# A change to a kernel

A Trainium2 kernel in raw Bass. Each change is traced through the code before it is run; then its result is given, and at the end why.

## The inputs

From the reference program:

~~~python
kernel_name = 'mk_conv_preact_d2_conv_nhwc256_r4_dc814e'
~~~

The reference program's inputs, by name, type and shape:

~~~text
x: float32 [32, 32, 32, 64]
L0_conv_q: float32 [2, 16]
L0_conv_Wk: float32 [64, 32]
L0_conv_Wv: float32 [64, 32]
L0_conv_Wmlp: float32 [32, 4]
L0_conv_alpha: float32 []
L0_conv_We: float32 [4, 3, 3, 64, 64]
L0_conv_be: float32 [4, 64]
L1_conv_t_in_w: float32 [256, 64]
L1_conv_t_conv_w: float32 [128, 4]
L1_conv_t_conv_b: float32 [128]
L1_conv_t_xproj_w: float32 [36, 128]
L1_conv_t_dt_w: float32 [128, 4]
L1_conv_t_dt_b: float32 [128]
L1_conv_t_A_log: float32 [128, 16]
L1_conv_t_D: float32 [128]
L1_conv_t_out_w: float32 [64, 128]
L1_conv_d_in_w: float32 [256, 64]
L1_conv_d_conv_w: float32 [128, 4]
L1_conv_d_conv_b: float32 [128]
L1_conv_d_xproj_w: float32 [36, 128]
L1_conv_d_dt_w: float32 [128, 4]
L1_conv_d_dt_b: float32 [128]
L1_conv_d_A_log: float32 [128, 16]
L1_conv_d_D: float32 [128]
L1_conv_d_out_w: float32 [64, 128]
~~~

## The kernel

This version passes the check below. Parts that the changes do not touch are left out, as marked.

~~~python
from contextlib import ExitStack
import concourse.bass as bass
from concourse import mybir
IMAGES, SIDE, CH = 32, 32, 64
HEADS, DIM_HEAD, EXPERTS, STEPS = 2, 16, 4, 3
PIX = SIDE * SIDE // 2
ROWS2 = SIDE // 2
# ... lines 8 to 14 stand in the diff
def build(nc, x_in, wk, q, wvT, wmlp, alpha, we, be, mamba_w, out, mid_x, mid_n):
    f32, bf16 = mybir.dt.float32, mybir.dt.bfloat16
    ACT, ALU = mybir.ActivationFunctionType, mybir.AluOpType
    X = mybir.AxisListType.X
    ctx = ExitStack()
    def sb(name, shape, dt=f32):
        return ctx.enter_context(nc.sbuf_tensor(name, shape, dt))
    def sem(name):
        return ctx.enter_context(nc.semaphore(name))
    with ctx:
# ... lines 25 to 33 stand in the diff
        wk_sb = sb("wk_sb", [128, HEADS * DIM_HEAD])
        q_sb = sb("q_sb", [128, HEADS * DIM_HEAD])
        kq = sb("kq", [128, HEADS])
# ... lines 37 to 43 stand in the diff
        w_rows = sb("w_rows", [128, 2, INNER])
        w_cols = sb("w_cols", [128, 5, INNER])
        tap_diag = [sb(f"tap_diag{m}", [128, TAPS, INNER]) for m in range(2)]
# ... lines 47 to 57 left out
        two = range(2)
# ... lines 59 to 74 left out
        wdt_products = sem("wdt_products")
        diag_ready = sem("diag_ready")
        taps_spread = sem("taps_spread")
# ... lines 78 to 92 stand in the diff
            halves = (wi_rows, wi_rows) if m == 0 else wi_cols
            mamba_loads += [(wc[m][:], w["conv"]), (wd[m][:], w["d"]),
                            (halves[0][0:CH, :], w["in"]), (halves[1][CH:128, :], w["in"]),
# ... lines 96 to 98 left out
        norm_rows = nc.dram_tensor("norm_rows", (IMAGES, 128, ROWS2 * WIDE), f32, kind="Internal").ap()
        with ExitStack() as memory:
            s1 = stage1(nc, ctx, memory, x_in, mid_x, norm_rows, dict(
                neg_swap=neg_swap, both_par=both_par, pick=pick, spread=spread, route=route, ones=ones,
                group_mean=group_mean, tie=tie, gain=gain, we=we_sb, be=be_sb,
                first_loaded=(first_loaded, FIRST), experts_loaded=(experts_loaded, EXPERT),
                mamba_ready=mamba_ready, const_built=const_built, route_ready=route_ready))
        memory = ctx.enter_context(ExitStack())
# ... lines 107 to 109 left out
        p_conv = s1["p_conv"]
        def load_mamba(sp):
            for dst, src in mamba_loads:
                sp.dma_start(dst, src).then_inc(mamba_loaded, 16)
# ... lines 114 to 117 left out
        def prepare_vector(dve, part):
# ... lines 119 to 125 left out
            elif part == 2:
                dve.wait_ge(taps_spread, 1)
                for pair in range(2):
                    for half in range(2):
                        rows, k = slice(CH * half, CH * half + CH), TAPS - 1 - 2 * pair - half
                        nc.vector.tensor_tensor(w_rows[rows, pair, :], wi_rows[rows, 0:INNER],
                                                p_conv[2][rows, INNER * k:INNER * k + INNER], ALU.mult)
            else:
                dve.wait_ge(taps_spread, 2)
                for n, half, k in ((0, 0, 3), (1, 0, 1), (1, 1, 2), (2, 1, 0), (3, 1, 3), (3, 0, 2), (4, 1, 1), (4, 0, 0)):
                    rows = slice(CH * half, CH * half + CH)
# ... lines 137 to 175 left out
        def _(pool):
            def place(ap, fill, base, pattern, count):
                nc.gpsimd.affine_select(out=ap, in_=ap, compare_op=ALU.not_equal, fill=fill, base=base,
                                        pattern=pattern, channel_multiplier=1).then_inc(const_built, 1)
                pool.wait_ge(const_built, count)
            pool.wait_ge(const_memset, 1)
            n = 0
            for off in (0, 1, 64, 65):
                n += 1
                place(group_mean[:].rearrange("p (a g k) -> p a g k", a=2, k=2), 0.25, -off,
                      [[0, 2], [-2, 32], [0, 2]], n)
            pool.wait_ge(const_memset, 5)
            place(ident[:], 1.0, 0, [[-1, 128]], n + 1)
# ... lines 189 to 196 stand in the diff
        @block.vector
        def _(dve):
            nc.vector.memset(group_mean[:], 0.0).then_inc(const_memset, 1)
            nc.vector.memset(ident[:], 0.0).then_inc(const_memset, 1)
            nc.vector.memset(neg_swap[:], 0.0).then_inc(const_memset, 1)
            nc.vector.memset(pick[:], 0.0).then_inc(const_memset, 1)
            nc.vector.memset(spread[:], 0.0).then_inc(const_memset, 1)
# ... lines 204 to 212 stand in the diff
            dve.wait_ge(dve_chain, 2)
            for e in range(1, EXPERTS):
                nc.vector.memset(tie[:, e, 0:e], 1.0).then_inc(dve_chain, 1)
# ... lines 216 to 219 left out
            nc.vector.tensor_tensor(wk_sb[:], wk_sb[:], q_sb[:], ALU.mult).then_inc(dve_chain, 1)
            dve.wait_ge(dve_chain, 7)
            nc.vector.reduce_sum(kq[:], wk_sb[:].rearrange("p (n d) -> p n d", n=HEADS), X).then_inc(dve_chain, 1)
            dve.wait_ge(dve_chain, 8)
            for par in range(2):
# ... lines 225 to 240 stand in the diff
            dve.wait_ge(gain_act, 3)
            nc.vector.tensor_tensor(gain[:, 3:4], gain[:, 1:2], gain[:, 2:3], ALU.add).then_inc(dve_chain, 1)
# ... lines 243 to 248 left out
        def _(act):
            nc.scalar.preload_act_table_set("natural_log_exp_and_others")
            for dst, src in first_loads:
                act.dma_start(dst, src).then_inc(first_loaded, 16)
            for dst, src in expert_loads:
                act.dma_start(dst, src).then_inc(experts_loaded, 16)
            act.wait_ge(first_loaded, FIRST)
            nc.scalar.activation(gain[:, 1:2], gain[:, 0:1], ACT.Abs).then_inc(gain_act, 1)
            act.wait_ge(gain_act, 1)
            nc.scalar.activation(gain[:, 1:2], gain[:, 1:2], ACT.Exp, scale=-1.0).then_inc(gain_act, 1)
            act.wait_ge(gain_act, 2)
            nc.scalar.activation(gain[:, 1:2], gain[:, 1:2], ACT.Ln, bias=1.0).then_inc(gain_act, 1)
# ... lines 261 to 287 left out
def stage1(nc, ctx, memory, x_in, mid_x, norm_rows, c):
    f32 = mybir.dt.float32
    ACT, ALU = mybir.ActivationFunctionType, mybir.AluOpType
# ... lines 291 to 317 stand in the diff
    map_scratch = nc.dram_tensor("map_scratch", (2 * TEAM, PIX), f32, kind="Internal").ap()
    stats = sb("stats", [128, TEAM, 6])
    moments = sb("moments", [128, TEAM, 2])
    gn = sb("gn", [128, 10, TEAM])
    hold = sb("hold", [128, 1])
    top = sb("top", [128, 1])
    neg_top = sb("neg_top", [R, 1])
    parts = sb("parts", [128, 2])
    r = sb("r", [R, 1])
    kmap = sb("kmap", [R, 1])
    ratio = sb("ratio", [R, 1])
    ratios = sb("ratios", [R, TEAM * EXPERTS])
# ... lines 330 to 337 left out
    bias_e = sb("bias_e", [128, TEAM, EXPERTS])
    bias = [sb(f"bias_{g}", [128, TEAM]) for g in two]
    allowed = [sb(f"allowed_{g}", [128, TEAM, EXPERTS]) for g in two]
    penalty = [sb(f"penalty_{g}", [128, TEAM, EXPERTS]) for g in two]
# ... lines 342 to 349 stand in the diff
    x_loaded = [sem(f"s1_x_loaded{g}") for g in two]
    stored = [sem(f"s1_stored{g}") for g in two]
    gn_mean_in = sem("s1_gn_mean_in")
    gn_mean = sem("s1_gn_mean")
    gn_var_in = sem("s1_gn_var_in")
    gn_var = sem("s1_gn_var")
    gn_v = sem("s1_gn_v")
# ... lines 357 to 361 left out
    x_step = sem("s1_x_step")
    x1_ready = sem("s1_x1_ready")
    score_done = sem("s1_score_done")
    top_ready = sem("s1_top_ready")
    swap_done = sem("s1_swap_done")
    neg_top_ready = sem("s1_neg_top_ready")
    exp_done = sem("s1_exp_done")
    parts_ready = sem("s1_parts_ready")
    sum_done = sem("s1_sum_done")
    ratios_ready = sem("s1_ratios_ready")
    logit_done = sem("s1_logit_done")
    mod_w_ready = sem("s1_mod_w_ready")
    modul_done = sem("s1_modul_done")
    map_ready = sem("s1_map_ready")
# ... lines 376 to 382 left out
    w_ready = sem("s1_w_ready")
    padded_ready = sem("s1_padded_ready")
    shifted_ready = sem("s1_shifted_ready")
    conv_done = sem("s1_conv_done")
# ... lines 387 to 393 stand in the diff
    def each_phase(eng, slot):
        for i in range(BODIES):
            for k in range(PHASES):
# ... lines 397 to 416 left out
    def store_x(sp, g, body=BODIES - 1):
        sp.wait_ge(x1_ready, 8 * body + 4 * g + 4)
        for a in team:
            sp.dma_start(mid_x[2 * TEAM * body + TEAM * g + a], x1[g][a][:]).then_inc(stored[g], 16)
    def store_norm(sp, g, body=BODIES - 1):
        sp.wait_ge(x_out, 2 * body + g + 1)
        for a in team:
            sp.dma_start(norm_rows[2 * TEAM * body + TEAM * g + a],
                         xn[g][a][:].rearrange("p j w -> p (j w)")).then_inc(stored[g], 16)
    def sync_program(sp):
        def fetch(body, g):
            for a in team:
                sp.dma_start(x1[g][a][:], x_in[2 * TEAM * body + TEAM * g + a]).then_inc(x_loaded[g], 16)
        def spread_map(P):
            sp.wait_ge(map_ready, P + 1)
            sp.dma_start(map_scratch[:], map_rows[:]).then_inc(map_stored, 16)
            ge(sp, padded_ready, 4 * P)
            sp.wait_ge(map_stored, 16 * P + 16)
            for h in two:
                rows = map_scratch[TEAM * h:TEAM * h + TEAM].rearrange("a n -> (a n)")
                sp.dma_start(map_all[CH * h:CH * h + CH, :, :].rearrange("p a n -> p (a n)"),
                             rows.partition_broadcast(CH)).then_inc(map_loaded, 16)
# ... lines 439 to 446 left out
                sp.wait_ge(stored[k - 2], 32 * TEAM * i)
                fetch(i, k - 2)
# ... lines 449 to 461 stand in the diff
        bank = p_conv[a]
        pe.wait_ge(w_ready, 4 * P + a + 1)
        pe.wait_ge(padded_ready, 4 * P + a + 1)
        if k:
            conv_taken(pe, i, k - 1, a)
        elif i:
# ... lines 468 to 483 stand in the diff
        if a == 2:
            group_mean(pe, 4 * BODIES - 2)
        conv_anti(pe, BODIES - 1, PHASES - 1, a)
        if a == 2:
            group_var(pe, 4 * BODIES - 2)
    def last_norm(pe):
# ... lines 490 to 507 stand in the diff
        def total(P):
            pe.wait_ge(parts_ready, P + 1)
# ... lines 510 to 516 stand in the diff
            nc.tensor.matmul(p_modul[:], mod_w[:], attn[:], start=True, stop=True).then_inc(modul_done, 1)
        def slot(i, k, before, after):
            norm = norm_in_phase(i, k, before, after)
            P = i * PHASES + k
            last = (i, k - 1) if k else (i - 1, PHASES - 1)
# ... lines 522 to 533 stand in the diff
                prepare(pe, 0)
            total(P)
            if norm:
# ... lines 537 to 543 left out
            if runs_conv:
                for a in (2, 3):
                    conv_main(pe, *last, a)
# ... lines 547 to 564 stand in the diff
        nc.scalar.activation(gn[:, 4, :], gn[:, 3, :], ACT.Ln).then_inc(gn_ln, 1)
        act.wait_ge(gn_ln, n + 1)
        nc.scalar.activation(gn[:, 5, :], gn[:, 4, :], ACT.Exp, scale=-0.5).then_inc(gn_rs, 1)
    def norm_apply(act, n, kind, pair):
        act.wait_ge(gn_scale, n + 1)
        for a in team:
            src, dst = ((fresh[pair][a][:], xc[pair][a][:]) if kind == "in" else
# ... lines 572 to 586 stand in the diff
        norm_apply(act, 4 * BODIES - 2 + g, "out", g)
    def scalar_program(act, prepare):
        def step_out(i, k, a):
            g = k % 2
            act.wait_ge(conv_done, 4 * (i * PHASES + k) + a + 1)
            nc.scalar.activation(xc[g][a][:], p_conv[a][:], ACT.Identity,
                                 bias=bias[g][:, a:a + 1]).then_inc(x_step, 1)
        def scale_experts(P, a):
            ge(act, w_ready, 4 * P + a - 1)
            b = a % 2
            nc.scalar.mul(mix0[b][:], c["we"][:, 0, :], wsel[:, a, 0:1]).then_inc(scaled, 1)
        def slot(i, k, before, after):
            P, g = i * PHASES + k, k % 2
            norm = norm_in_phase(i, k, before, after)
# ... lines 601 to 612 stand in the diff
                step_out(i, k - 1, 1)
            act.wait_ge(modul_done, P + 1)
            ge(act, map_stored, 16 * P)
            nc.scalar.activation(map_rows[:], p_modul[0:2 * TEAM, :], ACT.Identity, bias=1.0).then_inc(map_ready, 1)
# ... lines 617 to 622 stand in the diff
            if norm:
                norm_apply(act, *norm)
            if steps:
                step_out(i, k - 1, 2)
            scale_experts(P, 2)
# ... lines 628 to 638 stand in the diff
        each_phase(act, slot)
    def gpsimd_program(pool):
        for g in two:
            for a in team:
                nc.gpsimd.memset(padded[g][a][:, :, 0:1], 0.0).then_inc(zeroed, 1)
                nc.gpsimd.memset(padded[g][a][:, :, SIDE + 1:], 0.0).then_inc(zeroed, 1)
                nc.gpsimd.memset(xn[g][a][:, :, 0:PAD], 0.0).then_inc(zeroed, 1)
        def slot(i, k, before, after):
            P, g = i * PHASES + k, k % 2
            pool.wait_ge(map_loaded, 32 * P + 32)
            for a in team:
                ge(pool, conv_done, 4 * (P - 2) + a + 1)
                nc.gpsimd.tensor_tensor(padded[g][a][:, :, 1:SIDE + 1],
                                        map_all[:, a, :].rearrange("p (j w) -> p j w", j=ROWS2),
                                        xc[g][a][:].rearrange("p (j w) -> p j w", j=ROWS2),
                                        ALU.mult).then_inc(padded_ready, 1)
        each_phase(pool, slot)
    n_links = [0]
    def chain(dve, ins):
        n_links[0] += 1
        ins.then_inc(link, 1)
        dve.wait_ge(link, n_links[0])
    def norm_moments(dve, src):
# ... lines 662 to 665 left out
        for a in team:
            ag = nc.vector.bn_aggr(moments[:, a, :], stats[:, a, :])
        ag.then_inc(gn_mean_in, 1)
    def norm_variance_in(dve, n, free=None):
# ... lines 670 to 682 stand in the diff
            chain(dve, nc.vector.tensor_tensor(gn[:, 6, :], gn[:, src_r, :], gn[:, src_r, :], ALU.mult))
            chain(dve, nc.vector.tensor_tensor(gn[:, 6, :], gn[:, 6, :], gn[:, 3, :], ALU.mult))
            chain(dve, nc.vector.tensor_scalar(gn[:, 6, :], gn[:, 6, :], -0.5, 1.5, ALU.mult, ALU.add))
            chain(dve, nc.vector.tensor_tensor(gn[:, dst_r, :], gn[:, 6, :], gn[:, src_r, :], ALU.mult))
        nc.vector.scalar_tensor_tensor(gn[:, 7, :], gn[:, 0, :], -1.0, gn[:, 9, :],
                                       ALU.mult, ALU.mult).then_inc(gn_scale, 1)
    def step_last(dve, i, g, some):
        k = 2 * (STEPS - 1) + g
        dve.wait_ge(x_loaded[g], 16 * TEAM * i + 16 * TEAM)
        for a in some:
            dve.wait_ge(conv_done, 4 * (i * PHASES + k) + a + 1)
            nc.vector.scalar_tensor_tensor(x1[g][a][:], p_conv[a][:], bias[g][:, a:a + 1], x1[g][a][:],
                                           ALU.add, ALU.add).then_inc(x1_ready, 1)
    def x1_complete(dve, i, g):
        dve.wait_ge(x1_ready, 8 * i + 4 * g + 4)
    def mix_first(dve, P, g, a):
        dve.wait_ge(scaled, 4 * P + a + 1)
        nc.vector.scalar_tensor_tensor(mix0[a % 2][:], c["we"][:, 1, :], wsel[:, a, 1:2], mix0[a % 2][:],
                                       ALU.mult, ALU.add).then_inc(mix_ready, 1)
    def mix_second(dve, P, g, a):
        dve.wait_ge(mix_ready, 8 * P + (1, 2, 5, 6)[a])
        nc.vector.scalar_tensor_tensor(mix0[a % 2][:], c["we"][:, 2, :], wsel[:, a, 2:3], mix0[a % 2][:],
                                       ALU.mult, ALU.add).then_inc(mix_ready, 1)
# ... lines 706 to 725 stand in the diff
            norm_moments(dve, x1[0])
            norm_variance_in(dve, n - 1, (x_out, 2 * BODIES - 2))
# ... lines 728 to 738 left out
    def vector_program(dve, prepare):
        def slot(i, k, before, after):
# ... lines 741 to 747 left out
            norm = norm_in_phase(i, k, before, after)
            if norm:
                number, kind, pair = norm
                body = i + 1 if k == PHASES - 1 else i
                src = fresh[pair] if kind == "in" else x1[pair]
# ... lines 753 to 759 left out
            if t == 0:
                nc.vector.memset(allowed[g][:], 1.0)
                chain(dve, nc.vector.memset(penalty[g][:], 0.0))
            if norm:
                if kind == "in":
# ... lines 765 to 777 stand in the diff
                                                     allowed[1 - g][:, :, 0:3], ALU.is_gt, ALU.mult))
                chain(dve, nc.vector.tensor_scalar(penalty[1 - g][:], allowed[1 - g][:], -1.0, 1e9, ALU.add, ALU.mult))
            if norm:
                norm_variance_in(dve, number, free)
            if P == 0:
# ... lines 783 to 801 stand in the diff
            dve.wait_ge(logit_done, P + 1)
            chain(dve, nc.vector.tensor_tensor(logit[:], p_small[:, P_LOGIT].rearrange("p (a e) -> p a e", e=EXPERTS),
                                          allowed[g][:], ALU.mult))
# ... lines 805 to 826 left out
            nc.vector.tensor_tensor(wsel[:], chosen[:], per_image(5), ALU.mult).then_inc(wsel_ready, 1)
# ... lines 828 to 850 left out
    return dict(
# ... lines 852 to 855 left out
        p_conv=p_conv, x_norm=x_norm, conv_done=conv_done, w_ready=w_ready, padded_ready=padded_ready,
        map_ready=map_ready, map_stored=map_stored, exp_done=exp_done, parts_ready=parts_ready,
        modul_done=modul_done, x1_ready=x1_ready, stored=stored, gn_v=gn_v)
def stage2(nc, ctx, memory, mid_x, norm_rows, out, c, early, s1):
# ... lines 860 to 863 left out
    N = STATES
    HALF = SIDE // 2
    ROWS, COLS = 0, 1
    BODIES = IMAGES - 2
    DEEP = 8
    LAG = 5
    AHEAD = 4
    CHUNK = 2
    CHUNKS = N // CHUNK
# ... lines 873 to 880 left out
    def sb(name, shape, dt=f32):
        return memory.enter_context(nc.sbuf_tensor(name, shape, dt))
    def ps(name):
        return memory.enter_context(nc.psum_tensor(name, [128, 512], f32))
    def sem(name):
        return ctx.enter_context(nc.semaphore(name))
# ... lines 887 to 895 stand in the diff
    gate = early["gate"] + [sb(f"gate{n}", [128, PIX]) for n in (2, 3)]
    rows_out = sb("rows_out", [128, SIDE, ROWS2])
    gated = [sb(f"gated{b}", [128, PIX]) for b in two]
# ... lines 899 to 908 left out
    norm_loaded = [sem(f"norm_loaded{h}") for h in two]
    resid_loaded = sem("resid_loaded")
    out_stored = sem("out_stored")
    conv_done = sem("conv_done")
# ... lines 913 to 922 left out
    padded = sem("padded")
# ... lines 924 to 940 left out
    def ge(eng, s, value):
        if value > 0:
            eng.wait_ge(s, value)
    def gate_of(unit):
        m, half, image = unit
# ... lines 946 to 970 left out
    def spread_chunk(sp, u, k):
        ge(sp, read_done, PAIRS * u + k + 1 - PAIRS)
        part = bc_scratch[u % 2][CHUNK * k:CHUNK * k + CHUNK].rearrange("s j n -> (s j n)")
        sp.dma_start(bc_all[k][:].rearrange("p s j n -> p (s j n)"),
                     part.partition_broadcast(128)).then_inc(bc_loaded[k], 16)
    def spread_first(sp):
# ... lines 977 to 986 stand in the diff
        for h in two:
            ge(sp, z_done, before + h)
            rows = norm_rows[image, CH * h:CH * h + CH, :]
            sp.dma_start(norm_in[h][0:CH, :], rows).then_inc(norm_loaded[h], 16)
            sp.dma_start(norm_in[h][CH:128, 1:], rows[:, 0:SEQS * WIDE - 1]).then_inc(norm_loaded[h], 16)
# ... lines 992 to 1024 left out
    def project_conv(pe, u, unit):
        m, half, image = unit
# ... lines 1027 to 1032 left out
        if m == ROWS:
            for pair in two:
                mm = nc.tensor.matmul(p_a[:], w_rows[:, pair, :],
                                      rows_of(half)[:, :, PAD - 2 * pair:PAD - 2 * pair + SIDE],
                                      start=(pair == 0), stop=(pair == 1))
        else:
            for p, terms in ((0, ((0, 0), (1, 1), (2, 2))), (1, ((3, 0), (4, 1)))):
                for n, shift in terms:
                    mm = nc.tensor.matmul(p_a[:, 256 * p:256 * p + 256], w_cols[:, n, :],
# ... lines 1042 to 1044 left out
    def project_z(pe, u, unit):
        m, half, _ = unit
# ... lines 1047 to 1050 left out
        else:
            for p in two:
                mm = nc.tensor.matmul(p_b[:, 256 * p:256 * p + 256], wi_cols[p][:, INNER:],
# ... lines 1054 to 1081 left out
    def tensor_program(pe):
# ... lines 1083 to 1088 left out
        def project_out(u, b, unit, rows_used):
            m, half, _ = unit
# ... lines 1091 to 1203 left out
    def scalar_program(act, last_root, last_apply):
        def leave_rows(u, b, unit):
            _, half, image = unit
            rows = slice(CH * half, CH * half + CH)
# ... lines 1208 to 1213 left out
        def leave_cols(u, unit):
            _, half, image = unit
# ... lines 1216 to 1267 left out
    def gpsimd_program(pool):
        def read_states(u, b, s):
# ... lines 1270 to 1276 stand in the diff
        def make_dtx(u, b):
            pool.wait_ge(dt_ready, u + 1)
            ge(pool, dtx_copied, u - 1)
            nc.gpsimd.tensor_tensor(dtx[b][:], dt[b][:].rearrange("p q t -> p (q t)"), xconv[b][:],
                                    ALU.mult).then_inc(dtx_ready, 1)
        def make_drive(u, b, s):
            n = BY_POOL.index(s)
            pool.wait_ge(bc_loaded[s // CHUNK], 16 * u + 16)
# ... lines 1285 to 1287 left out
            nc.gpsimd.tensor_tensor(pool_drive[n][:], dtx[b][:].unsqueeze(1).broadcast_to([128, 2, PIX]),
                                    bc_all[s // CHUNK][:, :, 0, :], ALU.mult).then_inc(pool_drive_done, 1)
# ... lines 1290 to 1300 left out
        pool.wait_ge(s1["w_ready"], 96)
# ... lines 1302 to 1308 left out
    def vector_program(dve, last_norm):
# ... lines 1310 to 1316 left out
        def scan_pair(u, p):
# ... lines 1318 to 1323 left out
            at = 2 * p % DEEP
# ... lines 1325 to 1362 left out
def kernel(**inputs):
# ... lines 1364 to 1375 left out
        return np.concatenate([a, a], axis=0)
    x = np.asarray(inputs["x"]).reshape(32, 16, 2, 32, 64).transpose(0, 2, 4, 1, 3).reshape(32, 128, 512)
    wv = np.asarray(inputs["L0_conv_Wv"])
    we = np.asarray(inputs["L0_conv_We"])
    per_parity = []
# ... lines 1381 to 1388 stand in the diff
        give("in_q", np.asarray(inputs["L0_conv_q"]).reshape(32)),
        give("in_wvT", both(wv).T.reshape(2, 16, 128).transpose(1, 0, 2)),
        give("in_wmlp", np.asarray(inputs["L0_conv_Wmlp"]).reshape(2, 16, 4).transpose(1, 0, 2)),
# ... lines 1392 to 1413 left out
~~~

## The check

Each version is built for the chip and then run in the instruction-level simulator with its race detector on. The run must end, and the outputs must be finite and agree with the reference within bounds. A version can fail by a data race, a semaphore race, a deadlock, NaN or inf, wrong values, a read of memory that it has not written, or a refusal by the build. The simulator fills memory that was never written with NaN and refuses most reads of bytes that still belong to an earlier tile.

## Change 1, to the kernel above

~~~diff
--- before.py
+++ after.py
@@ -8,7 +8,7 @@
 INNER, STATES, TAPS = 128, 16, 4
 SEQS = PIX // SIDE
 UNITS = IMAGES * 4
-MAIN, ANTI = 3 * 128, 3 * 64
+MAIN, ANTI = 3 * 128, 4 * 64
 PHASES = 2 * STEPS
 PAD = TAPS - 1
 WIDE = SIDE + PAD
@@ -25,9 +25,9 @@
         ident = sb("ident", [128, 128])
         neg_swap = sb("neg_swap", [128, 128])
         both_par = sb("both_par", [128, 128])
-        pick = sb("pick", [64, 4, EXPERTS])
-        spread = sb("spread", [64, 128])
-        route = sb("route", [128, 4, 144])
+        pick = sb("pick", [128, 4, EXPERTS])
+        spread = sb("spread", [128, 128])
+        route = sb("route", [128, 2, 32])
         ones = sb("ones", [128, 128])
         group_mean = sb("group_mean", [128, 128])
         tie = sb("tie", [128, EXPERTS, EXPERTS])
@@ -37,7 +37,7 @@
         wv_sb = sb("wv_sb", [DIM_HEAD, HEADS, 128])
         wmlp_sb = sb("wmlp_sb", [DIM_HEAD, HEADS, EXPERTS])
         gain = sb("gain", [128, 4])
-        we_sb = sb("we_sb", [128, EXPERTS, 2 * MAIN])
+        we_sb = sb("we_sb", [128, EXPERTS, MAIN + ANTI])
         be_sb = sb("be_sb", [128, EXPERTS])
         wi_rows = sb("wi_rows", [128, 2 * INNER])
         wi_cols = [sb(f"wi_cols{p}", [128, 2 * INNER]) for p in range(2)]
@@ -78,15 +78,11 @@
         a_exp = sem("a_exp")
         mamba_ready = sem("mamba_ready")
         dve_chain = sem("dve_chain")
-        def anti_of(rows, half, e):
-            return we_sb[rows, e, MAIN:].rearrange("p (d c) -> p d c", d=3)[:, :, 64 * half:64 * half + 64]
         first_loads = [(wk_sb[:], wk), (q_sb[:], q.partition_broadcast(128)), (wv_sb[:], wvT), (wmlp_sb[:], wmlp),
                        (gain[:, 0:1], alpha.partition_broadcast(128))]
-        expert_loads = [(be_sb[:], be), (we_sb[:, :, 0:MAIN], we[:, :, 0:MAIN])]
-        for par in range(2):
-            rows = slice(64 * par, 64 * par + 64)
-            for e in range(EXPERTS):
-                expert_loads.append((anti_of(rows, 1 - par, e), we[rows, e, MAIN:].rearrange("p (d c) -> p d c", d=3)))
+        BOTH, ONE = MAIN + 128, MAIN + 192
+        expert_loads = [(be_sb[:], be), (we_sb[:, :, 0:BOTH], we[:, :, 0:BOTH]),
+                        (we_sb[0:64, :, ONE:], we[0:64, :, BOTH:]), (we_sb[64:128, :, BOTH:ONE], we[64:128, :, BOTH:])]
         mamba_loads = []
         for m in range(2):
             w = mamba_w[m]
@@ -189,8 +185,8 @@
             place(neg_swap[:].rearrange("p (b h i) -> p b h i", h=2, i=8), -1.0, -8, [[-16, 8], [8, 2], [-1, 8]], n + 2)
             n += 2
             for off in (0, 4):
-                place(pick[:], 1.0, -off, [[-16, 4], [-1, EXPERTS]], n + 1)
-                place(spread[:].rearrange("p (r h a) -> p r h a", r=16, h=2), 1.0, -off, [[0, 16], [-8, 2], [-16, 4]], n + 2)
+                place(pick[:], 1.0, -off, [[-32, 4], [-1, EXPERTS]], n + 1)
+                place(spread[:].rearrange("p (r h a) -> p r h a", r=16, h=2), 1.0, -off, [[0, 16], [-8, 2], [-32, 4]], n + 2)
                 n += 2
             s1["gpsimd"](pool)
             s2["gpsimd"](pool)
@@ -204,9 +200,8 @@
             nc.vector.memset(ones[:], 1.0).then_inc(const_memset, 1)
             nc.vector.memset(tie[:], 0.0).then_inc(dve_chain, 1)
             nc.vector.memset(route[:], 0.0).then_inc(dve_chain, 1)
-            for e in range(EXPERTS):
-                for par in range(2):
-                    nc.vector.memset(anti_of(slice(64 * par, 64 * par + 64), par, e), 0.0)
+            nc.vector.memset(we_sb[0:64, :, BOTH:ONE], 0.0)
+            nc.vector.memset(we_sb[64:128, :, ONE:], 0.0)
             s1["norm_first"](dve)
             nc.vector.memset(wi_cols[0][CH:128, :], 0.0)
             nc.vector.memset(wi_cols[1][0:CH, :], 0.0)
@@ -225,16 +220,14 @@
                 rows = slice(64 * par, 64 * par + 64)
                 for n in range(HEADS):
                     at = 8 * par + 4 * n
-                    nc.vector.tensor_scalar(route[rows, :, at:at + EXPERTS],
-                                            ones[rows, 0:16].rearrange("p (a e) -> p a e", e=EXPERTS),
+                    nc.vector.tensor_scalar(route[rows, 0, at:at + EXPERTS], ones[rows, 0:EXPERTS],
                                             kq[rows, n:n + 1], DIM_HEAD ** -0.5, ALU.mult, ALU.mult)
             dve.wait_ge(small_products, 2)
             for par in range(2):
                 rows = slice(64 * par, 64 * par + 64)
                 for n in range(HEADS):
-                    at = 64 + 8 * par + 4 * n
-                    copied = nc.vector.tensor_copy(route[rows, :, at:at + EXPERTS],
-                                                   p_conv[n][rows, 0:EXPERTS].unsqueeze(1).broadcast_to([64, 4, EXPERTS]))
+                    at = 8 * par + 4 * n
+                    copied = nc.vector.tensor_copy(route[rows, 1, at:at + EXPERTS], p_conv[n][rows, 0:EXPERTS])
             copied.then_inc(route_ready, 1)
             nc.vector.tensor_scalar(gain[:, 2:3], gain[:, 0:1], 0.0, None, ALU.max).then_inc(dve_chain, 1)
             dve.wait_ge(dve_chain, 9)
@@ -291,27 +284,28 @@
     X = mybir.AxisListType.X
     TEAM = 4
     BODIES = IMAGES // (2 * TEAM)
-    R = TEAM * 4 * HEADS * 2
-    ZEROS, ZEROS_DVE = 2 * TEAM * 3, 2 * TEAM * 2 + 2
+    R = 128
+    ZEROS, ZEROS_DVE = 2 * TEAM * 3, 4 * TEAM
     def sb(name, shape, dt=f32):
         return memory.enter_context(nc.sbuf_tensor(name, shape, dt))
     def sem(name):
         return ctx.enter_context(nc.semaphore(name))
     team, two = range(TEAM), range(2)
     fresh = [[sb(f"fresh_{g}{a}", [128, PIX]) for a in team] for g in two]
-    xc, padded, shifted, w_mixed, x1, xn = [], [], [], [], [], []
+    xc, padded, w_mixed, x1, xn = [], [], [], [], []
     for g in two:
         xc.append([sb(f"xc_{g}{a}", [128, PIX]) for a in team])
         padded.append([sb(f"pad_{g}{a}", [128, ROWS2, SIDE + 2]) for a in team])
-        shifted.append([sb(f"shf_{g}{a}", [128, ROWS2, SIDE + 2]) for a in team])
-        w_mixed.append([sb(f"wm_{g}{a}", [128, 2, 3, 128]) for a in team])
+        w_mixed.append([sb(f"wm_{g}{a}", [128, MAIN + ANTI]) for a in team])
         if g == 0:
-            mix0 = [sb(f"mix0_{b}", [128, 768]) for b in two]
+            mix0 = [sb(f"mix0_{b}", [128, MAIN + ANTI]) for b in two]
             map_all = sb("map_all", [128, TEAM, PIX])
-            attn_map = sb("attn_map", [128, PIX])
-            attn, map_rows = attn_map[0:R, :], attn_map[R:R + 2 * TEAM, :]
+            attn = sb("attn", [R, PIX])
             scrap = sb("scrap", [R, PIX])
             mod_w = sb("mod_w", [R, 128])
+            map_rows = sb("map_rows", [2 * TEAM, PIX])
+    above_rows = [sb(f"above_{a}", [128, ROWS2, SIDE + 2]) for a in team]
+    below_rows = [sb(f"below_{a}", [128, ROWS2, SIDE + 2]) for a in team]
     for g in two:
         x1.append([sb(f"x1_{g}{a}", [128, PIX]) for a in team])
         xn.append([sb(f"xn_{g}{a}", [128, ROWS2, WIDE]) for a in team])
@@ -342,8 +336,8 @@
     p_route = memory.enter_context(nc.psum_tensor("p_route", [128, 512], f32))
     p_conv = [memory.enter_context(nc.psum_tensor(f"p_conv{a}", [128, 512], f32)) for a in team]
     p_modul = memory.enter_context(nc.psum_tensor("p_modul", [128, 512], f32))
+    p_value = memory.enter_context(nc.psum_tensor("p_value", [128, 512], f32))
     p_small = memory.enter_context(nc.psum_tensor("p_small", [128, 512], f32))
-    p_gn = memory.enter_context(nc.psum_tensor("p_gn", [128, 512], f32))
     P_SWAP, P_SUM, P_LOGIT = slice(0, 1), slice(8, 10), slice(16, 16 + TEAM * EXPERTS)
     P_MEAN, P_VAR = slice(0, TEAM), slice(16, 16 + TEAM)
     fresh_in = [sem(f"s1_fresh{g}") for g in two]
@@ -387,7 +381,7 @@
     zeroed = sem("s1_zeroed")
     zeroed_dve = sem("s1_zeroed_dve")
     link = sem("s1_link")
-    route = c["route"][:].rearrange("p a m -> p (a m)")
+    route = c["route"]
     def ge(eng, s, value):
         if value > 0:
             eng.wait_ge(s, value)
@@ -449,13 +443,16 @@
         for g in two:
             fetch(0, g)
         each_phase(sp, slot)
-    def group_mean(pe, n):
+    def p_gn(n):
+        return p_small if n >= 4 * BODIES - 2 else p_modul
+    def group_mean(pe, n, maps=0):
         pe.wait_ge(gn_mean_in, n + 1)
-        nc.tensor.matmul(p_gn[:, P_MEAN], c["group_mean"][:], moments[:, :, 0],
+        ge(pe, map_ready, maps)
+        nc.tensor.matmul(p_gn(n)[:, P_MEAN], c["group_mean"][:], moments[:, :, 0],
                          start=True, stop=True).then_inc(gn_mean, 1)
     def group_var(pe, n):
         pe.wait_ge(gn_var_in, n + 1)
-        nc.tensor.matmul(p_gn[:, P_VAR], c["group_mean"][:], gn[:, 2, :],
+        nc.tensor.matmul(p_gn(n)[:, P_VAR], c["group_mean"][:], gn[:, 2, :],
                          start=True, stop=True).then_inc(gn_var, 1)
     def conv_main(pe, i, k, a):
         g, P = k % 2, i * PHASES + k
@@ -468,16 +465,21 @@
             conv_taken(pe, i - 1, PHASES - 1, a)
         elif a == 0:
             pe.wait_ge(c["mamba_ready"], 1)
+            pe.wait_ge(zeroed, ZEROS)
+            pe.wait_ge(zeroed_dve, ZEROS_DVE)
         for dx in range(3):
-            nc.tensor.matmul(bank[:], w_mixed[g][a][:, 0, dx, :], padded[g][a][:, :, dx:dx + SIDE],
+            nc.tensor.matmul(bank[:], w_mixed[g][a][:, 128 * dx:128 * dx + 128], padded[g][a][:, :, dx:dx + SIDE],
                              start=(dx == 0), stop=False)
     def conv_anti(pe, i, k, a):
         g, P = k % 2, i * PHASES + k
         bank = p_conv[a]
         pe.wait_ge(shifted_ready, 4 * P + a + 1)
-        for dx in range(3):
-            mm = nc.tensor.matmul(bank[:], w_mixed[g][a][:, 1, dx, :], shifted[g][a][:, :, dx:dx + SIDE],
-                                  start=False, stop=(dx == 2))
+        for n, dx in enumerate((0, 2)):
+            at = MAIN + 128 * n
+            nc.tensor.matmul(bank[0:64, :], w_mixed[g][a][:, at:at + 64], above_rows[a][:, :, dx:dx + SIDE],
+                             start=False, stop=(n == 1))
+            mm = nc.tensor.matmul(bank[64:128, :], w_mixed[g][a][:, at + 64:at + 128], below_rows[a][:, :, dx:dx + SIDE],
+                                  start=False, stop=(n == 1))
         mm.then_inc(conv_done, 1)
     def last_conv(pe, a):
         conv_main(pe, BODIES - 1, PHASES - 1, a)
@@ -490,18 +492,19 @@
         group_mean(pe, 4 * BODIES - 1)
         group_var(pe, 4 * BODIES - 1)
     def tensor_program(pe, prepare):
-        def score(i, k, a):
+        def scores(i, k):
             g, t = k % 2, k // 2
             P = i * PHASES + k
-            if a == 0:
-                ge(pe, parts_ready, P)
+            ge(pe, parts_ready, P)
             if t == 0:
                 pe.wait_ge(x_norm, 2 * i + g + 1)
-            else:
-                pe.wait_ge(x_step, 16 * i + (4 * (k - 2) + a + 1))
-            mm = nc.tensor.matmul(p_route[:], route[:, 128 * a:128 * a + 128], xc[g][a][:], start=(a == 0), stop=(a == TEAM - 1))
-            if a == TEAM - 1:
-                mm.then_inc(score_done, 1)
+            for a in team:
+                if t:
+                    pe.wait_ge(x_step, 16 * i + (4 * (k - 2) + a + 1))
+                nc.tensor.matmul(p_route[32 * a:32 * a + 32, :], route[:, 0, :], xc[g][a][:], start=True, stop=True)
+            for a in team:
+                mm = nc.tensor.matmul(p_value[32 * a:32 * a + 32, :], route[:, 1, :], xc[g][a][:], start=True, stop=True)
+            mm.then_inc(score_done, 1)
         def swap(P):
             pe.wait_ge(top_ready, P + 1)
             nc.tensor.matmul(p_small[:, P_SWAP], c["neg_swap"][:], top[:], start=True, stop=True).then_inc(swap_done, 1)
@@ -510,7 +513,7 @@
             nc.tensor.matmul(p_small[:, P_SUM], c["both_par"][:], parts[:], start=True, stop=True).then_inc(sum_done, 1)
         def logits(P):
             pe.wait_ge(ratios_ready, P + 1)
-            nc.tensor.matmul(p_small[:, P_LOGIT], c["ones"][0:R, :], ratios[:], start=True, stop=True).then_inc(logit_done, 1)
+            nc.tensor.matmul(p_small[:, P_LOGIT], c["ones"][:], ratios[:], start=True, stop=True).then_inc(logit_done, 1)
         def modulation(P):
             pe.wait_ge(mod_w_ready, P + 1)
             ge(pe, map_ready, P)
@@ -522,12 +525,12 @@
             runs_conv = k > 0 or before
             if runs_conv:
                 conv_main(pe, *last, 0)
-            score(i, k, TEAM - 1)
+            scores(i, k)
             if runs_conv:
                 conv_anti(pe, *last, 0)
             swap(P)
             if norm:
-                group_mean(pe, norm[0])
+                group_mean(pe, norm[0], P)
             if runs_conv:
                 conv_main(pe, *last, 1)
             else:
@@ -547,18 +550,11 @@
                     conv_anti(pe, *last, a)
             else:
                 prepare(pe, 2)
-            if after:
-                for a in range(TEAM - 1):
-                    score(*((i, k + 1) if k < PHASES - 1 else (i + 1, 0)), a)
         pe.wait_ge(c["const_built"], 4)
         group_mean(pe, 0)
         group_var(pe, 0)
         pe.wait_ge(c["route_ready"], 1)
-        for a in range(TEAM - 1):
-            score(0, 0, a)
         pe.wait_ge(c["const_built"], 10)
-        pe.wait_ge(zeroed, ZEROS)
-        pe.wait_ge(zeroed_dve, ZEROS_DVE)
         each_phase(pe, slot)
     def group_root(act, n):
         act.wait_ge(gn_v, n + 1)
@@ -572,15 +568,22 @@
                         (x1[pair][a][:].rearrange("p (j w) -> p j w", w=SIDE), xn[pair][a][:, :, PAD:]))
             o = nc.scalar.activation(dst, src, ACT.Identity, scale=gn[:, 9, a:a + 1], bias=gn[:, 7, a:a + 1])
         o.then_inc(x_norm if kind == "in" else x_out, 1)
-    def shift(act, P, g, a):
-        ge(act, conv_done, 4 * (P - 2) + a + 1)
-        act.wait_ge(padded_ready, 4 * P + a + 1)
-        nc.scalar.copy(shifted[g][a][0:64, 0:ROWS2 - 1, :], padded[g][a][0:64, 1:, :])
-        nc.scalar.copy(shifted[g][a][64:128, 1:ROWS2, :],
-                       padded[g][a][64:128, :ROWS2 - 1, :]).then_inc(shifted_ready, 1)
+    def shift(act, P, g, a, pieces):
+        if pieces[0] == 0:
+            ge(act, conv_done, 4 * (P - 1) + a + 1)
+            act.wait_ge(padded_ready, 4 * P + a + 1)
+        src, up, down = padded[g][a], above_rows[a], below_rows[a]
+        if 0 in pieces:
+            nc.scalar.copy(up[64:128, 1:, :], src[64:128, :ROWS2 - 1, :])
+        if 1 in pieces:
+            nc.scalar.copy(up[0:64, 1:, 0:SIDE + 1], src[64:128, :ROWS2 - 1, 1:])
+        if 2 in pieces:
+            nc.scalar.copy(down[0:64, :ROWS2 - 1, :], src[0:64, 1:, :])
+        if 3 in pieces:
+            nc.scalar.copy(down[64:128, :ROWS2 - 1, 0:SIDE + 1], src[0:64, 1:, 1:]).then_inc(shifted_ready, 1)
     def last_shifts(act):
         for a in (2, 3):
-            shift(act, BODIES * PHASES - 1, 1, a)
+            shift(act, BODIES * PHASES - 1, 1, a, range(4))
     def last_root(act, g):
         group_root(act, 4 * BODIES - 2 + g)
     def last_apply(act, g):
@@ -601,12 +604,18 @@
             steps = 1 <= k <= PHASES - 2
             act.wait_ge(neg_top_ready, P + 1)
             ge(act, modul_done, P)
-            nc.scalar.activation(attn[:], p_route[0:R, :], ACT.Exp, bias=neg_top[:],
-                                 accum_out=parts[0:R, 1:2]).then_inc(exp_done, 1)
+            nc.scalar.activation(attn[:], p_route[:], ACT.Exp, bias=neg_top[:],
+                                 accum_out=parts[:, 1:2]).then_inc(exp_done, 1)
+            if P:
+                shift(act, P - 1, 1 - g, 1, (1, 2, 3))
             if steps:
                 step_out(i, k - 1, 0)
+            if P:
+                shift(act, P - 1, 1 - g, 2, range(4))
             if norm:
                 group_root(act, norm[0])
+            if P:
+                shift(act, P - 1, 1 - g, 3, (0, 1))
             act.wait_ge(wexp_in, P + 1)
             nc.scalar.activation(prob[:], logit[:], ACT.Exp, scale=1.0 / 1.5).then_inc(wexp_done, 1)
             if steps:
@@ -617,6 +626,8 @@
             if P == 0:
                 prepare(act)
                 act.wait_ge(*c["experts_loaded"])
+            if P:
+                shift(act, P - 1, 1 - g, 3, (2, 3))
             act.wait_ge(wsel_ready, P + 1)
             scale_experts(P, 0)
             scale_experts(P, 1)
@@ -628,11 +639,8 @@
             scale_experts(P, 3)
             if steps:
                 step_out(i, k - 1, 3)
-            shift(act, P, g, 0)
-            shift(act, P, g, 1)
-            if after:
-                shift(act, P, g, 2)
-                shift(act, P, g, 3)
+            shift(act, P, g, 0, range(4))
+            shift(act, P, g, 1, (0,) if after else range(4))
         group_root(act, 0)
         norm_apply(act, 0, "in", 0)
         act.wait_ge(zeroed, ZEROS)
@@ -670,13 +678,13 @@
         dve.wait_ge(gn_mean, n + 1)
         if free:
             ge(dve, *free)
-        chain(dve, nc.vector.tensor_copy(gn[:, 0, :], p_gn[:, P_MEAN]))
+        chain(dve, nc.vector.tensor_copy(gn[:, 0, :], p_gn(n)[:, P_MEAN]))
         chain(dve, nc.vector.tensor_tensor(gn[:, 1, :], moments[:, :, 0], gn[:, 0, :], ALU.subtract))
         chain(dve, nc.vector.tensor_tensor(gn[:, 2, :], gn[:, 1, :], gn[:, 1, :], ALU.mult))
         nc.vector.tensor_tensor(gn[:, 2, :], gn[:, 2, :], moments[:, :, 1], ALU.add).then_inc(gn_var_in, 1)
     def norm_variance(dve, n):
         dve.wait_ge(gn_var, n + 1)
-        nc.vector.tensor_scalar(gn[:, 3, :], p_gn[:, P_VAR], 1e-5, None, ALU.add).then_inc(gn_v, 1)
+        nc.vector.tensor_scalar(gn[:, 3, :], p_gn(n)[:, P_VAR], 1e-5, None, ALU.add).then_inc(gn_v, 1)
     def norm_scale(dve, n):
         dve.wait_ge(gn_rs, n + 1)
         for src_r, dst_r in ((5, 8), (8, 9)):
@@ -706,20 +714,19 @@
     def mix_last(dve, P, g, a):
         dve.wait_ge(mix_ready, 8 * P + (3, 4, 7, 8)[a])
         ge(dve, conv_done, 4 * (P - 2) + a + 1)
-        nc.vector.scalar_tensor_tensor(w_mixed[g][a][:].rearrange("p m d c -> p (m d c)"), c["we"][:, 3, :],
+        nc.vector.scalar_tensor_tensor(w_mixed[g][a][:], c["we"][:, 3, :],
                                        wsel[:, a, 3:4], mix0[a % 2][:], ALU.mult, ALU.add).then_inc(w_ready, 1)
     def norm_first(dve):
-        nc.vector.memset(top[64:128, :], 0.0).then_inc(zeroed_dve, 1)
-        nc.vector.memset(parts[64:128, :], 0.0).then_inc(zeroed_dve, 1)
         dve.wait_ge(fresh_in[0], 16 * TEAM)
         norm_moments(dve, fresh[0])
         norm_variance_in(dve, 0)
         norm_variance(dve, 0)
         norm_scale(dve, 0)
-        for g in two:
-            for a in team:
-                nc.vector.memset(shifted[g][a][0:64, ROWS2 - 1, :], 0.0).then_inc(zeroed_dve, 1)
-                nc.vector.memset(shifted[g][a][64:128, 0, :], 0.0).then_inc(zeroed_dve, 1)
+        for a in team:
+            nc.vector.memset(above_rows[a][:, 0, :], 0.0).then_inc(zeroed_dve, 1)
+            nc.vector.memset(above_rows[a][0:64, 1:, SIDE + 1:], 0.0).then_inc(zeroed_dve, 1)
+            nc.vector.memset(below_rows[a][:, ROWS2 - 1, :], 0.0).then_inc(zeroed_dve, 1)
+            nc.vector.memset(below_rows[a][64:128, :ROWS2 - 1, SIDE + 1:], 0.0).then_inc(zeroed_dve, 1)
     def last_vector(dve, part):
         last, n = (BODIES - 1, 1), 4 * BODIES - 1
         if part == 0:
@@ -765,13 +772,13 @@
                     dve.wait_ge(fresh_in[pair], 16 * TEAM * body + 16 * TEAM)
                 norm_moments(dve, src)
             dve.wait_ge(score_done, P + 1)
-            nc.vector.reduce_max(top[0:R, :], p_route[0:R, :], X).then_inc(top_ready, 1)
+            nc.vector.reduce_max(top[:], p_route[:], X).then_inc(top_ready, 1)
             late(mix_first, 2, 3)
             if P == 0:
                 prepare(dve, 0)
             dve.wait_ge(swap_done, P + 1)
             dve.wait_ge(top_ready, P + 1)
-            nc.vector.scalar_tensor_tensor(neg_top[:], top[0:R, :], -1.0, p_small[0:R, P_SWAP],
+            nc.vector.scalar_tensor_tensor(neg_top[:], top[:], -1.0, p_small[:, P_SWAP],
                                            ALU.mult, ALU.min).then_inc(neg_top_ready, 1)
             if 1 <= k <= 2 * (STEPS - 1):
                 chain(dve, nc.vector.scalar_tensor_tensor(allowed[1 - g][:, :, 0:3], rank[:, :, 0:3], 0.5,
@@ -783,19 +790,19 @@
                 prepare(dve, 1)
             dve.wait_ge(exp_done, P + 1)
             nc.vector.tensor_tensor_reduce(
-                out=scrap[:], in0=p_route[64:64 + R, :], in1=attn[:], scale=1.0, scalar=0.0,
-                op0=ALU.mult, op1=ALU.add, accum_out=parts[0:R, 0:1]).then_inc(parts_ready, 1)
+                out=scrap[:], in0=p_value[:], in1=attn[:], scale=1.0, scalar=0.0,
+                op0=ALU.mult, op1=ALU.add, accum_out=parts[:, 0:1]).then_inc(parts_ready, 1)
             late(mix_second, 2, 3)
             if P == 0:
                 prepare(dve, 2)
             dve.wait_ge(sum_done, P + 1)
-            chain(dve, nc.vector.reciprocal(r[:], p_small[0:R, P_SUM][:, 1:2]))
-            chain(dve, nc.vector.tensor_tensor(ratio[:], p_small[0:R, P_SUM][:, 0:1], r[:], ALU.mult))
+            chain(dve, nc.vector.reciprocal(r[:], p_small[:, P_SUM][:, 1:2]))
+            chain(dve, nc.vector.tensor_tensor(ratio[:], p_small[:, P_SUM][:, 0:1], r[:], ALU.mult))
             nc.vector.tensor_scalar(ratios[:], c["pick"][:].rearrange("p a e -> p (a e)"), ratio[:], None, ALU.mult).then_inc(ratios_ready, 1)
             if norm:
                 norm_variance(dve, number)
             late(mix_last, 2)
-            chain(dve, nc.vector.tensor_scalar(kmap[:], r[:], float(PIX), c["gain"][0:R, 3:4], ALU.mult, ALU.mult))
+            chain(dve, nc.vector.tensor_scalar(kmap[:], r[:], float(PIX), c["gain"][:, 3:4], ALU.mult, ALU.mult))
             ge(dve, modul_done, P)
             nc.vector.tensor_scalar(mod_w[:], c["spread"][:], kmap[:], None, ALU.mult).then_inc(mod_w_ready, 1)
             late(mix_last, 3)
@@ -887,9 +894,11 @@
     two, four = range(2), range(4)
     norm_in, xconv, soft, relu, dt, dtx, bc_rows = (
         early[k] for k in ("norm_in", "xconv", "soft", "relu", "dt", "dtx", "bc_rows"))
-    bc_all = [sb(f"bc_all{k}", [128, CHUNK, 2, PIX]) for k in range(CHUNKS - 1)]
+    FREE_EARLY = 5
+    bc_all = [sb(f"bc_all{k}", [128, CHUNK, 2, PIX]) for k in range(FREE_EARLY)]
     pool_drive = [sb(f"pool_drive{b}", [128, 2, PIX]) for b in two]
     decays = sb("decays", [128, DEEP, PIX])
+    bc_all += [sb(f"bc_all{k}", [128, CHUNK, 2, PIX]) for k in range(FREE_EARLY, CHUNKS - 1)]
     state = sb("state", [128, DEEP, PIX])
     read = sb("read", [128, DEEP, PIX])
     bc_all.append(sb(f"bc_all{CHUNKS - 1}", [128, CHUNK, 2, PIX]))
@@ -977,10 +986,12 @@
         store_rows(sp, 0)
         sp.wait_ge(s1["x_norm"], 8)
         sp.wait_ge(s1["conv_done"], 92)
-        sp.wait_ge(s1["w_ready"], 96)
-        for k in range(CHUNKS - 1):
+        for k in range(FREE_EARLY):
             spread_chunk(sp, 0, k)
     def spread_rest(sp):
+        sp.wait_ge(s1["conv_done"], 96)
+        for k in range(FREE_EARLY, CHUNKS - 1):
+            spread_chunk(sp, 0, k)
         sp.wait_ge(s1["stored"][0], STORED)
         spread_chunk(sp, 0, CHUNKS - 1)
     def fetch_norm(sp, image, before):
@@ -1270,7 +1281,7 @@
             pool.wait_ge(bc_loaded[s // CHUNK], 16 * u + 16)
             ge(pool, y_added, N * u + s + 2 - DEEP)
             pool.wait_ge(scan_done, PAIRS * u + s // 2 + 1)
-            if u == 0 and s == DEEP - 2:
+            if u == 0 and s == 4:
                 pool.wait_ge(s1["stored"][0], STORED)
             nc.gpsimd.tensor_tensor(read[:, s % DEEP:s % DEEP + 2, :], state[:, s % DEEP:s % DEEP + 2, :],
                                     bc_all[s // CHUNK][:, :, 1, :], ALU.mult).then_inc(read_done, 1)
@@ -1381,8 +1392,9 @@
     for par in range(2):
         main = [we[:, par - out_par + 1] for out_par in range(2)]
         main = np.stack(main, axis=2).transpose(3, 0, 1, 2, 4).reshape(64, 4, 384)
-        anti = we[:, 2 if par == 0 else 0].transpose(2, 0, 1, 3).reshape(64, 4, 192)
-        per_parity.append(np.concatenate([main, anti], axis=2))
+        up, down = we[:, 0].transpose(2, 0, 1, 3), we[:, 2].transpose(2, 0, 1, 3)
+        anti = [up[:, :, 1], down[:, :, 0], down[:, :, 2]] if par == 0 else [up[:, :, 0], down[:, :, 1], up[:, :, 2]]
+        per_parity.append(np.concatenate([main] + anti, axis=2))
     args = [
         give("in_x", x),
         give("in_wk", both(np.asarray(inputs["L0_conv_Wk"]))),
~~~

### Trace

1. Hunks in order.
- ANTI 192→256. pick, spread and route are resized; `we_sb` and `w_mixed` become 640 wide. `expert_loads` becomes four DMAs, with two zero memsets.
- pick/spread patterns step 32 per image. route is filled as [128, 2, 32].
- R=128, ZEROS_DVE=16. `shifted` gives way to `above_rows`/`below_rows`, one set for both groups. `attn` and `map_rows` are split.
- PSUM: `p_value` is added and `p_gn` goes; its uses move to `p_modul`, or to `p_small` for n≥14.
- `conv_anti` is four matmuls. `scores` is unsplit. The `zeroed` waits move. `shift` is cut into pieces.
- Stage 2: bc_all is split 5+2+1 around pool_drive and decays; waits move; the pool guard goes from s=6 to s=4.
- Host anti weights are reordered.

2. Are the weights right? Output parity 0 uses columns MAIN..+64 and BOTH..ONE on `above_rows`. Its partitions 64:128 hold the upper row unshifted, with host `up0` at dx=0 and `up2` at dx=2. Partitions 0:64 hold it shifted by one column (`src[64:128, :ROWS2 - 1, 1:]`), with `up1` at dx=0 and zero at dx=2. Parity 1 has `down0`, `down2` on 0:64 and `down1` then zero on 64:128. Each tap occurs once. Host width is 384+192=576: the loads take 0:512, then 512:576 twice, matching ONE=576 and ANTI's end 640.

3. Is every byte of `above_rows` written? Row 0 and column 33 of 0:64 are memset; pieces 0 and 1 write the rest, 33 columns wide. `below_rows` is symmetric. Four memsets for each of four images give 16. PE takes `zeroed` 24 and `zeroed_dve` 16 in `conv_main` at i=k=a=0, before the first read. The we_sb zeros reach ACT through `wsel_ready`, from a later DVE instruction.

4. Scores: four M=32 matmuls at partitions 0, 32, 64, 96, each `start=True`. The Trainium skill gives those as legal column tiles and clears bits per bank × quadrant, so none harms another. Columns 16..31 of route are zero: score 0, exp 1, value 0, sum positive, ratio 0, with pick and spread zero there. No NaN arises. Before rewriting, PE has `parts_ready` P, and DVE's reduce had itself waited on `exp_done`, so both banks are free. const_built still ends at 10.

5. `conv_anti` writes halves of a bank that `conv_main` opened on all 128 partitions; `start=False` accumulates. The halves are disjoint column tiles under one full-K row tile. The increment sits on the last matmul, and the Trainium skill states matmuls complete in program order.

6. `p_modul` is shared with the group norm. group_mean in slot P waits `map_ready` ≥ P, so ACT has read map P-1. DVE reads mean, then variance, before its mod_w instruction; modulation(P) waits `mod_w_ready` P+1. So its write follows both reads. At n=14 and 15 the results go to p_small: DVE's logit read for P=23 comes before the moments that release group_mean(14). There are eight banks: route, four conv, modul, value, small. p_small now stands where p_gn stood. p_value takes p_small's old place, and its final read is earlier in the phase than the old p_small logit read.

7. Can the shared shift buffers be overwritten early? Piece 0 waits `conv_done` 4(P-1)+a+1, after P-1's last read. P=1, a=0 waits 1, which slot 1's conv_anti gives. Is there a cycle? PE in slot P needs shift(P-1,0), from the previous slot's end. Image 1's remaining pieces follow exp(P), which of slot P's PE work needs only scores and swap, both ahead of conv_anti 1 on PE. Image 2 waits 4(P-2)+3, already met. Image 3's last pieces follow map(P), which needs modulation and not conv 3; the `for a in (2, 3)` block comes after that part of the slot. At P=23 `after` is false, so image 1 is complete in the slot and `last_shifts` does 2 and 3. padded is rewritten at P+2 only after conv P, hence after its shift.

8. Stage 2 overlay, bytes from the start of stage 1: fresh to 16384, xc0 24576, pad0 33280, wm0 43520, mix0 48640, map_all 56832, attn to map_rows 63488, xc1 71680, pad1 80384, wm1 90624, above 99328, below 108032, x1_0 116224, xn_0 125184, x1_1 133376. Does stage 2 start at 0 with bc_all? In the old layout read's s=6 began at 110592 and x1_0 at 111104, which fits the old guard.
- bc_all0–4 end at 40960, inside wm0: conv_done 92 and x_norm 8 suffice, so dropping w_ready 96 is harmless there.
- pool_drive, to 49152, covers wm0's tail and mix0: pool has w_ready 96, and bc_loaded carries conv_done 92.
- decays, to 65536, covers map_all, attn, scrap, mod_w, map_rows and 2 KiB of xc1. ACT has padded_ready 96, which implies the map DMAs, and modul_done 24.
- bc_all5–6, to 81920, touch xc1, pad1, wm1: conv_done 96.
- state, to 98304: DVE waited for the last convs in step_last.
- read: s=4 spans 106496–110592 and is the first to reach x1_0 at 108032, which is the new guard. s=2 ends at 106496.
- bc_all7, to 122880, lies in x1_0/xn_0: stored[0].

9. gate2/gate3 follow. gate3, 124928–126976, now crosses from xn_0 into x1_1 at 125184, where formerly both were in xn_0. Its writers and waits are left out. gated lay in x1_1 before as well, so some guard on stored[1] must exist for it. Whether gate3's writer is behind it cannot be read. This stays open.

10. Space: route and we_sb lose 2048 bytes each, w_mixed 4096, mix0 1024; map_rows adds 2048; above plus below equals the old shifted. Allocation shrinks. Each DVE instruction has at most one PSUM tensor input.

11. Nothing printed leads to a failure. The riskiest new accesses are the bc_all prefetch without w_ready, closed by wm0 ending at 43520 above 40960, and gate3 over x1_1, whose guard is not printed. A pass is forecast; a data race in the stage 2 overlay is the main alternative.

Verdict before the run: it passes the check (chance of passing: 72 in 100).

### Result

The version passed the check.

## Why change 1 passed

A near version failed with a data race:

~~~text
PsumBankConflict: PSUM bank conflict (core 0): DVE READ(p_small) and the earlier PE WRITE(p_small) both use PSUM bank 7, partitions 0-31, and nothing orders them: the earlier instruction is PE instruction #14 and engine DVE is only synchronized with PE instructions through #13.
Prior Instruction I-28785 :  PE Matmult wait:S[s1_gn_mean_in]>=2 out=[dt.float32@p_small_set+64:[[512, 128], [1, 4]]] in=[dt.float32@moments_set:[[8, 128], [2, 4]], dt.float32@group_mean_set:[[128, 128], [1, 128]]] start_tensor_calc=True stop_tensor_calc=True tile_size=(128, 128) tile_position=(0, 0)  update:S[s1_gn_mean]++1
[cut]
~~~

From that version to this one:

~~~diff
--- before.py
+++ after.py
@@ -340,5 +340,5 @@
     p_small = memory.enter_context(nc.psum_tensor("p_small", [128, 512], f32))
     P_SWAP, P_SUM, P_LOGIT = slice(0, 1), slice(8, 10), slice(16, 16 + TEAM * EXPERTS)
-    P_MEAN, P_VAR = slice(64, 64 + TEAM), slice(80, 80 + TEAM)
+    P_MEAN, P_VAR = slice(0, TEAM), slice(16, 16 + TEAM)
     fresh_in = [sem(f"s1_fresh{g}") for g in two]
     x_loaded = [sem(f"s1_x_loaded{g}") for g in two]
@@ -444,11 +444,14 @@
             fetch(0, g)
         each_phase(sp, slot)
-    def group_mean(pe, n):
+    def p_gn(n):
+        return p_small if n >= 4 * BODIES - 2 else p_modul
+    def group_mean(pe, n, maps=0):
         pe.wait_ge(gn_mean_in, n + 1)
-        nc.tensor.matmul(p_small[:, P_MEAN], c["group_mean"][:], moments[:, :, 0],
+        ge(pe, map_ready, maps)
+        nc.tensor.matmul(p_gn(n)[:, P_MEAN], c["group_mean"][:], moments[:, :, 0],
                          start=True, stop=True).then_inc(gn_mean, 1)
     def group_var(pe, n):
         pe.wait_ge(gn_var_in, n + 1)
-        nc.tensor.matmul(p_small[:, P_VAR], c["group_mean"][:], gn[:, 2, :],
+        nc.tensor.matmul(p_gn(n)[:, P_VAR], c["group_mean"][:], gn[:, 2, :],
                          start=True, stop=True).then_inc(gn_var, 1)
     def conv_main(pe, i, k, a):
@@ -528,5 +531,5 @@
             swap(P)
             if norm:
-                group_mean(pe, norm[0])
+                group_mean(pe, norm[0], P)
             if runs_conv:
                 conv_main(pe, *last, 1)
@@ -676,5 +679,5 @@
         if free:
             ge(dve, *free)
-        chain(dve, nc.vector.tensor_copy(gn[:, 0, :], p_small[:, P_MEAN]))
+        chain(dve, nc.vector.tensor_copy(gn[:, 0, :], p_gn(n)[:, P_MEAN]))
         chain(dve, nc.vector.tensor_tensor(gn[:, 1, :], moments[:, :, 0], gn[:, 0, :], ALU.subtract))
         chain(dve, nc.vector.tensor_tensor(gn[:, 2, :], gn[:, 1, :], gn[:, 1, :], ALU.mult))
@@ -682,5 +685,5 @@
     def norm_variance(dve, n):
         dve.wait_ge(gn_var, n + 1)
-        nc.vector.tensor_scalar(gn[:, 3, :], p_small[:, P_VAR], 1e-5, None, ALU.add).then_inc(gn_v, 1)
+        nc.vector.tensor_scalar(gn[:, 3, :], p_gn(n)[:, P_VAR], 1e-5, None, ALU.add).then_inc(gn_v, 1)
     def norm_scale(dve, n):
         dve.wait_ge(gn_rs, n + 1)
~~~

The weakest place is the group norm, which has lost its own PSUM bank. PE issues `swap(P)` and then `group_mean(pe, norm[0], P)`. DVE, after `swap_done`, reads `p_small[:, P_SWAP]`, with no wait on the mean matmul.

In the near version that matmul wrote `p_small`. Its message shows PE #14 waiting `s1_gn_mean_in` >= 2, so n=1, and writing `p_small` at +64, while DVE is synchronized only through #13. The DVE read is not named; the `P_SWAP` read is likely. By the Trainium skill, disjoint columns do not help: a PE write and a VectorE read of one bank and quadrant collide, so the near fault could harm a chip too, where the two overlap in time (not run).

Here `return p_small if n >= 4 * BODIES - 2 else p_modul` puts n=1 into `p_modul`. That bank's other users are ordered:
- `ge(pe, map_ready, maps)` with maps=P holds the mean matmul until ACT has read map P-1.
- `gn_var_in` follows the DVE mean copy.
- `modulation(P)` waits `mod_w_ready`, whose DVE instruction stands after `norm_variance`.

Of the group norms only n=14 and 15 use `p_small`, after the last phase's reads.

The trace in hindsight. Step 6 decided it: it ordered the shared `p_modul` bank by `map_ready`, the order of the DVE reads and `mod_w_ready`. It did not name the `P_SWAP` read that makes `p_small` unsafe inside a slot.

Two steps are loose. Step 3's 33 columns hold for piece 1 alone; piece 0 copies all 34. Step 8's list for `pool_drive` leaves out the first 512 bytes of `map_all` (48640 to 49152), which Pool itself reads in stage 1 after `map_loaded`.

The byte map of step 8 recounts correctly: 43520 for wm0's end, 40960 for five bc_all, and s=4 at 106496 to 110592 over x1_0 at 108032. Its claims about stage 2 ACT waits rest on left-out lines. Step 6's order for n=14 rests partly on them too. Step 9's "some guard on stored[1] must exist" is a guess. The pass shows that the detector found no race on gate3 in the simulator.

To carry over. When a PSUM bank is given up and its tiles move into a shared one, check, for each write at its new place, every other engine's read of that whole bank that falls between its waits, even at disjoint columns.
